# A change to a kernel

A Trainium2 kernel in Tile. Each change is traced through the code before it is run; then its result is given, and at the end why.

## The kernel

This version passes the check below. Parts that the changes do not touch are left out, as marked.

~~~python
from contextlib import ExitStack
import concourse.bass as bass
import concourse.tile as tile
from concourse import mybir
from concourse.bass import ds
from concourse._compat import with_exitstack
F32 = mybir.dt.float32
BF16 = mybir.dt.bfloat16
I32 = mybir.dt.int32
AF = mybir.ActivationFunctionType
OP = mybir.AluOpType
AX = mybir.AxisListType
ET = mybir.EngineType
P = 128
D = 128
H = 4
C = D // H
HW = C + 1
AW = H * HW
RW = AW + H
VW = RW + 1
T = 14
CE = P * T
S = T + 2
G = 4
LN_EPS = 1e-5
FAR = float(1 << 20)
LOW = -3e37
@with_exitstack
def gnn_kernel(ctx: ExitStack, tc: tile.TileContext, a: dict, out: bass.AP):
    nc = tc.nc
    N = out.shape[0]
    E = a["edge_attr_128"].shape[0]
    NCH = a["dst_rows"].shape[0]
    NB = -(-N // P)
    groups = [(c, min(G, NCH - c)) for c in range(0, NCH - G, G)]
    last = groups[-1][0] + groups[-1][1]
    groups += [(c, 1) for c in range(last, NCH)]
    group_of = {c: (g, c - g[0]) for g in groups for c in range(g[0], g[0] + g[1])}
    const = ctx.enter_context(tc.tile_pool(name="const", bufs=1))
    dram = ctx.enter_context(tc.tile_pool(name="dram", bufs=1, space=bass.MemoryType.DRAM))
    flag = const.tile([1, 1], I32, name="flag")
    n0i = const.tile([1, NCH + 1], I32, name="n0i")
    nc.sync.dma_start(n0i, a["n0_row"])
    srcs = const.tile([P, NCH, T], I32, name="srcs")
    rel = const.tile([P, NCH, T], F32, name="rel")
    same = const.tile([P, NCH, S], F32, name="same")
    lastf = const.tile([P, NCH, T], BF16, name="lastf")
    thru = const.tile([P, NCH, 2], F32, name="thru")
    nid = const.tile([P, NCH], F32, name="nid")
    khot = const.tile([P, NCH], F32, name="khot")
    pcol = const.tile([P, 1], F32, name="pcol")
    nc.sync.dma_start(pcol, a["c_col"])
    ones = const.tile([P, 1], F32, name="ones")
    nc.vector.memset(ones, 1.0)
    ident = const.tile([P, P], F32, name="ident")
    nc.sync.dma_start(ident, a["c_ident"])
    wlr = const.tile([P, 2, D], F32, name="wlr")
    nc.sync.dma_start(wlr[:, 0, :], a["L0_gnn_W_l"])
    nc.sync.dma_start(wlr[:, 1, :], a["L0_gnn_W_r"])
    xl_d = dram.tile([NB * P, D], F32, name="xl_d")
    x1_d = dram.tile([NB * P + P, D], F32, name="x1_d")
    with tc.tile_pool(name="pw", bufs=1) as pw, tc.tile_pool(name="pv", bufs=2) as pv, \
            tc.tile_pool(name="pp", bufs=2, space=bass.MemoryType.PSUM) as pp:
        dsth = pw.tile([P, NCH, S], I32, name="dsth")
        nc.scalar.dma_start(dsth, a["dst_halo"].rearrange("p (c s) -> p c s", s=S))
        n0b = pw.tile([P, 2, NCH + 1], I32, name="n0b")
        nc.scalar.dma_start(n0b[:, 0, :], a["n0_row"].to_broadcast([P, NCH + 1]))
        nc.scalar.dma_start(n0b[:, 1, :NCH], a["dl_row"].to_broadcast([P, NCH]))
        nc.scalar.dma_start(srcs, a["src_lay"].rearrange("p (c t) -> p c t", t=T))
        n0f = pw.tile([P, NCH + 1], F32, name="n0f")
        nc.vector.tensor_copy(n0f, n0b[:, 0, :])
        dlf = pw.tile([P, NCH], F32, name="dlf")
        nc.vector.tensor_copy(dlf, n0b[:, 1, :NCH])
        bad = pw.tile([P, 4], F32, name="bad")
        kd = pw.tile([P, NCH], F32, name="kd")
        nc.vector.tensor_sub(kd, n0f[:, 1:], n0f[:, :NCH])
        nc.vector.tensor_scalar(khot, kd, pcol, None, op0=OP.is_equal)
        nc.vector.tensor_scalar(nid, n0f[:, :NCH], pcol, None, op0=OP.add)
        odd = pw.tile([P, 3, NCH], F32, name="odd")
        nc.vector.tensor_scalar(odd[:, 0, :], kd, 1.0, None, op0=OP.is_lt)
        nc.vector.tensor_scalar(odd[:, 1, :], kd, float(P - 1), None, op0=OP.is_gt)
        nc.vector.tensor_tensor(odd[:, 2, :NCH - 1], dlf[:, :NCH - 1], n0f[:, 1:NCH], op=OP.is_gt)
        nc.vector.tensor_scalar(odd[:, 2, NCH - 1:], n0f[:, NCH - 2:NCH - 1], float(N - P), None,
                                op0=OP.is_gt)
        nc.vector.tensor_reduce(bad[:, 0:1], odd.rearrange("p k c -> p (k c)"), axis=AX.X, op=OP.max)
        dstf = pw.tile([P, NCH, S], F32, name="dstf")
        nc.vector.tensor_copy(dstf, dsth)
        down = pw.tile([P, NCH, S - 1], F32, name="down")
        nc.vector.tensor_tensor(down, dstf[:, :, :S - 1], dstf[:, :, 1:], op=OP.is_gt)
        nc.vector.tensor_reduce(bad[:, 1:2], down.rearrange("p c s -> p (c s)"), axis=AX.X, op=OP.max)
        nc.vector.tensor_max(bad[:, 2:3], bad[:, 0:1], bad[:, 1:2])
        pb = pp.tile([1, 1], F32, name="pb", bufs=1)
        nc.tensor.matmul(pb, bad[:, 2:3], ones, start=True, stop=True)
        nc.vector.tensor_scalar(flag, pb, 0.0, None, op0=OP.is_equal)
        nc.vector.memset(same[:, :, 0:1], 0.0)
        nc.vector.tensor_tensor(same[:, :, 1:], dstf[:, :, :S - 1], dstf[:, :, 1:], op=OP.is_equal)
        nc.vector.tensor_scalar(lastf, same[:, :, 2:], -1.0, 1.0, op0=OP.mult, op1=OP.add)
        nc.vector.tensor_sub(rel, dstf[:, :, 1:T + 1],
                             n0f[:, :NCH, None].to_broadcast([P, NCH, T]))
        nc.vector.tensor_tensor(thru[:, :, 0], dstf[:, :, 0], dstf[:, :, T], op=OP.is_equal)
        nc.vector.tensor_tensor(thru[:, :, 1], dstf[:, :, 1], dstf[:, :, T + 1], op=OP.is_equal)
        nc.vector.tensor_scalar(thru, thru, -1.0, -LOW, op0=OP.add, op1=OP.mult)
        XG = 7
        x_of = a["x_pad"][:NB * P, :].rearrange("(p g) d -> p g d", g=NB)
        xl_of = xl_d[:, :].rearrange("(p g) d -> p g d", g=NB)
        for b0 in range(0, NB, XG):
            n = min(XG, NB - b0)
            xt = pv.tile([P, XG, D], F32, name="xt", bufs=3)
            nc.sync.dma_start(xt[:, :n], x_of[:, b0:b0 + n, :])
            xs = pv.tile([P, XG, D], F32, name="xs", bufs=3)
            for j0 in range(0, n, 4):
                m = min(4, n - j0)
                pT = pp.tile([P, 4, P], F32, name="pT")
                for j in range(m):
                    nc.tensor.transpose(pT[:, j, :], xt[:, j0 + j, :], ident)
                xT = pv.tile([P, 4, P], F32, name="xT")
                nc.scalar.copy(xT[:, :m], pT[:, :m])
                pl = pp.tile([P, 4, D], F32, name="pl")
                for j in range(m):
                    nc.tensor.matmul(pl[:, j, :], xT[:, j, :], wlr[:, 0, :], start=True, stop=True)
                nc.vector.tensor_copy(xs[:, j0:j0 + m], pl[:, :m])
            nc.sync.dma_start(xl_of[:, b0:b0 + n, :], xs[:, :n])
    fits = nc.values_load(flag[0:1, 0:1], min_val=0, max_val=1)
    with tc.If(fits > 0) as cond:
        fast_path(tc, a, out, locals())
    with cond.Else():
        general_path(tc, a, out)
@with_exitstack
def fast_path(ctx: ExitStack, tc: tile.TileContext, a: dict, out: bass.AP, g: dict):
    nc = tc.nc
    N, E, NCH, groups, group_of = (g[k] for k in ("N", "E", "NCH", "groups", "group_of"))
    n0i, srcs, rel, same, lastf, thru, nid, khot, pcol, ident, wlr, xl_d, x1_d = (g[k] for k in (
        "n0i", "srcs", "rel", "same", "lastf", "thru", "nid", "khot", "pcol", "ident", "wlr",
        "xl_d", "x1_d"))
    ctx.enter_context(tc.manual_schedule())
    cp = ctx.enter_context(tc.tile_pool(name="fc", bufs=1))
    iota = cp.tile([P, 1, P], F32, name="iota")
    nc.sync.dma_start(iota[:, 0, :], a["c_iota"][:, :P].to_broadcast([P, P]))
    rows = {}
    for name in ("L0_gnn_bias", "L0_gnn_ln_gamma", "L0_gnn_ln_beta", "L1_gnn_b2"):
        rows[name] = cp.tile([P, 1, D], F32, name=name)
        nc.sync.dma_start(rows[name][:, 0, :], a[name].to_broadcast([P, D]))
    w12 = cp.tile([P, 2, D], F32, name="w12")
    nc.sync.dma_start(w12[:, 0, :], a["L1_gnn_W1"])
    nc.sync.dma_start(w12[:, 1, :], a["L1_gnn_W2"])
    b1 = cp.tile([P, 1], F32, name="b1")
    nc.sync.dma_start(b1, a["L1_gnn_b1"])
    att = cp.tile([P, 1], F32, name="att")
    nc.sync.dma_start(att, a["L0_gnn_att"])
    heads = cp.tile([P, H], F32, name="heads")
    nc.sync.dma_start(heads, a["c_heads"])
    attm = cp.tile([P, H], F32, name="attm")
    nc.vector.tensor_scalar(attm, heads, att, None, op0=OP.mult)
    eps = cp.tile([P, 1], F32, name="eps")
    nc.vector.memset(eps, LN_EPS)
    eps2 = cp.tile([P, 1], F32, name="eps2")
    x1w = cp.tile([P, NCH, D], F32, name="x1w")
    def first_node(c, most=N):
        return nc.values_load(n0i[0:1, c:c + 1], engines=[ET.SP], min_val=0, max_val=most)
    def gather(pool, table, c):
        got = pool.tile([P, T, D], F32, name="got", bufs=4)
        for t in range(T):
            nc.gpsimd.indirect_dma_start(
                out=got[:, t, :], out_offset=None, in_=table[:N, :],
                in_offset=bass.IndirectOffsetOnAxis(ap=srcs[:, c, t:t + 1], axis=0))
        return got
    nrel = cp.tile([P, NCH, T], BF16, name="nrel")
    nc.vector.tensor_scalar(nrel, rel, -1.0, -FAR, op0=OP.mult, op1=OP.max)
    def edge_by_node(od, c, t0, m):
        for t in range(t0, t0 + m):
            nc.scalar.activation(od[:, t, :], iota[:, 0, :], AF.Abs, bias=nrel[:, c, t:t + 1])
        nc.scalar.activation(od[:, t0:t0 + m, :], od[:, t0:t0 + m, :], AF.Relu, bias=1.0, scale=-1.0)
    def layernorm(w, of, n):
        st = w.tile([P, G, 6], F32, name="st")
        mv = w.tile([P, G, 2], F32, name="mv")
        for j in range(n):
            nc.vector.bn_stats(st[:, j, :], of[:, j, :])
            nc.vector.bn_aggr(mv[:, j, :], st[:, j, :])
        sd = w.tile([P, G], F32, name="sd")
        nc.scalar.activation(sd[:, :n], mv[:, :n, 1], AF.Sqrt, bias=eps)
        nc.vector.reciprocal(sd[:, :n], sd[:, :n])
        for j in range(n):
            nc.vector.tensor_scalar(of[:, j, :], of[:, j, :], mv[:, j, 0:1], sd[:, j:j + 1],
                                    op0=OP.subtract, op1=OP.mult)
    with tc.tile_pool(name="ew", bufs=2) as ew, \
            tc.tile_pool(name="ep", bufs=1, space=bass.MemoryType.PSUM) as ep:
        quads = [(t, min(4, T - t)) for t in range(0, T, 4)]
        pairs = [(c, min(2, NCH - c)) for c in range(0, NCH, 2)]
        keep = []
        for i in range(2):
            mask = ew.tile([P, H * S + 1], F32, name=f"mask{i}", bufs=1)
            nc.vector.memset(mask[:, H * S:], LOW)
            rf = ew.tile([H, P + 1], F32, name=f"rf{i}", bufs=1)
            nc.vector.memset(rf[:, 0:1], LOW)
            rb = ew.tile([H, P + 1], F32, name=f"rb{i}", bufs=1)
            nc.vector.memset(rb[:, P:], LOW)
            keep.append((mask, rf, rb))
        live = {}
        def put(name, c, tile_):
            live[name, c] = tile_
            return tile_
        def load0(c):
            row = put("row", c, ew.tile([P, CE], I32, name="row"))
            for t0, m in quads:
                nc.sync.dma_start(row[:, t0 * P:(t0 + m) * P],
                                  a["dst_rows"][c:c + 1, t0 * P:(t0 + m) * P].to_broadcast([P, m * P]))
            if c % 2 == 0:
                put("x", c, ew.tile([P, 2, D], F32, name="xg", bufs=5))
            nc.sync.dma_start(live["x", c - c % 2][:, c % 2, :], a["x_pad"][ds(first_node(c), P), :])
        def nodes1(c):
            pn = put("pn", c, ep.tile([P, 4, P], F32, name="pn"))
            nc.tensor.transpose(pn[:, 0, :], live["x", c - c % 2][:, c % 2, :], ident)
            xT = put("xT", c, ew.tile([P, P], F32, name="xT"))
            nc.scalar.copy(xT, pn[:, 0, :])
        def nodes2(c):
            pn, xT = live.pop(("pn", c)), live.pop(("xT", c))
            nc.tensor.matmul(pn[:, 1, :], wlr[:, 0, :], xT, start=True, stop=False)
            nc.tensor.matmul(pn[:, 1, :], wlr[:, 1, :], xT, start=False, stop=True)
            nc.tensor.matmul(pn[:, 2:4, :], xT, wlr, start=True, stop=True)
            lks = put("lks", c, ew.tile([P, P], F32, name="lks"))
            nc.scalar.mul(lks, pn[:, 1, :], 0.2)
            nc.vector.tensor_max(lks, pn[:, 1, :], lks)
            sr = put("sr", c, ew.tile([P, RW + H], F32, name="sr", bufs=4))
            hd = sr[:, :AW].rearrange("p (h c) -> p h c", h=H)
            nc.vector.memset(hd[:, :, C:], 1.0)
            parts = put("parts", c, ew.tile([P, 3, D], BF16, name="parts"))
            nc.scalar.copy(parts[:, 0, :], pn[:, 3, :])
            nc.scalar.copy(hd[:, :, :C], pn[:, 2, :].rearrange("p (h c) -> p h c", h=H))
            put("pn", c, pn)
        def parts2(c):
            parts = live["parts", c]
            r1 = put("r1", c, ew.tile([P, D], F32, name="r1"))
            nc.vector.tensor_sub(r1, live.pop(("pn", c))[:, 3, :], parts[:, 0, :])
            nc.scalar.copy(parts[:, 1, :], r1)
        def parts3(c):
            parts = live["parts", c]
            nc.vector.tensor_sub(parts[:, 2, :], live.pop(("r1", c)), parts[:, 1, :])
        def nodes3(c):
            pm = ep.tile([P, 4 * P], F32, name="pm", bufs=2)
            nc.tensor.matmul(pm[:, :H], live.pop(("lks", c)), attm, start=True, stop=True)
            nc.vector.tensor_copy(live["sr", c][:, AW:RW], pm[:, :H])
        def node_by_edge(c, q):
            if q == 0:
                put("odt", c, ew.tile([P, CE], BF16, name="odt"))
            t0, m = quads[q]
            nc.vector.tensor_scalar(live["odt", c][:, t0 * P:(t0 + m) * P],
                                    live["row", c][:, t0 * P:(t0 + m) * P], nid[:, c:c + 1], None,
                                    op0=OP.is_equal)
        def products(c, q):
            t0, m = quads[q]
            ph = put("ph", (c, q), ep.tile([P, 4 * P], F32, name="ph", bufs=3))
            parts, odt, got = live["parts", c], live["odt", c], live["got", c]
            for k in range(3):
                nc.tensor.matmul(ph[:, :m * P], parts[:, k, :], odt[:, t0 * P:(t0 + m) * P],
                                 start=(k == 0), stop=False)
            for t in range(m):
                nc.tensor.matmul(ph[:, t * P:(t + 1) * P], got[:, t0 + t, :], ident,
                                 start=False, stop=(t == m - 1))
        def leaky(c, q):
            t0, m = quads[q]
            ph = live.pop(("ph", (c, q)))
            lk = put("lk", (c, q), ew.tile([P, 4 * P], F32, name="lk", bufs=3))
            nc.scalar.mul(lk[:, :m * P], ph[:, :m * P], 0.2)
            nc.vector.tensor_max(lk[:, :m * P], ph[:, :m * P], lk[:, :m * P])
        def away(c, t0, t1):
            if t0 == 0:
                put("od", c, ew.tile([P, T, P], F32, name="od"))
            for t in range(t0, t1):
                nc.scalar.activation(live["od", c][:, t, :], iota[:, 0, :], AF.Abs,
                                     bias=nrel[:, c, t:t + 1])
        def edge_by_node0(c):
            od = live["od", c]
            nc.scalar.activation(od, od, AF.Relu, bias=1.0, scale=-1.0)
        def scores(c, q):
            t0, m = quads[q]
            if q == 0:
                put("sc", c, ep.tile([P, H, T], F32, name="sc"))
            lk = live.pop(("lk", (c, q)))
            for t in range(m):
                nc.tensor.matmul(live["sc", c][:, :, t0 + t], lk[:, t * P:(t + 1) * P], attm,
                                 start=True, stop=True)
        def scan(o, m, d):
            nc.vector.tensor_tensor_scan(o, m, d, LOW, op0=OP.add, op1=OP.max)
        def weights1(c):
            mask, rf, rb = keep[c % 2]
            s = put("s", c, ew.tile([P, H * S], F32, name="s"))
            sv = s.rearrange("p (h s) -> p h s", h=H)
            nc.vector.memset(sv[:, :, 0:S:S - 1], LOW)
            nc.vector.tensor_scalar(mask[:, :H * S].rearrange("p (h s) -> p h s", h=H),
                                    same[:, c, None, :].to_broadcast([P, H, S]), -1.0, -LOW,
                                    op0=OP.add, op1=OP.mult)
            nc.scalar.copy(sv[:, :, 1:T + 1], live.pop(("sc", c)))
            fwd = put("fwd", c, ew.tile([P, H * S], F32, name="fwd"))
            bwd = put("bwd", c, ew.tile([P, H * S], F32, name="bwd"))
            scan(fwd, mask[:, :H * S], s)
            scan(bwd[:, ::-1], mask[:, :0:-1], s[:, ::-1])
        def weights2(c):
            fwd, bwd = live["fwd", c], live["bwd", c]
            pt = put("pt", c, ep.tile([P, 4 * P], F32, name="pm", bufs=2)[:H].rearrange(
                "h (k p) -> h k p", k=4))
            for i in range(2):
                nc.tensor.transpose(pt[:, 2 + i, :], thru[:, c, i:i + 1].to_broadcast([P, H]), ident)
            nc.tensor.transpose(pt[:, 0, :], fwd[:, T::S], ident)
            nc.tensor.transpose(pt[:, 1, :], bwd[:, 1::S], ident)
            rm = put("rm", c, ew.tile([H, 2, P], F32, name="rm"))
            nc.scalar.copy(rm, pt[:, 2:4, :])
        def weights3(c):
            mask, rf, rb = keep[c % 2]
            pt, rm = live.pop(("pt", c)), live.pop(("rm", c))
            scan(rf[:, 1:], rm[:, 0, :], pt[:, 0, :])
            scan(rb[:, P - 1::-1], rm[:, 1, ::-1], pt[:, 1, ::-1])
        def weights4(c):
            mask, rf, rb = keep[c % 2]
            pm = put("pm", c, ep.tile([P, 4 * P], F32, name="pm", bufs=2))
            nc.tensor.transpose(pm[:, :H], rf[:, :P], ident[:H, :H])
            nc.tensor.transpose(pm[:, H:2 * H], rb[:, 1:], ident[:H, :H])
        def weights5(c):
            mask, rf, rb = keep[c % 2]
            pm, s, fwd, bwd = (live.pop((k, c)) for k in ("pm", "s", "fwd", "bwd"))
            sv = s.rearrange("p (h s) -> p h s", h=H)
            nc.vector.tensor_copy(sv[:, :, 0:S:S - 1],
                                  pm[:, :2 * H].rearrange("p (k h) -> p h k", h=H))
            scan(fwd, mask[:, :H * S], s)
            scan(bwd[:, ::-1], mask[:, :0:-1], fwd[:, ::-1])
            mv = bwd.rearrange("p (h s) -> p h s", h=H)[:, :, 1:T + 1]
            arg = ew.tile([P, H, T], F32, name="arg")
            nc.vector.tensor_sub(arg, sv[:, :, 1:T + 1], mv)
            v = put("val", c, ew.tile([P, T, VW], F32, name="val"))
            vh = v[:, :, :AW].rearrange("p t (h c) -> p t h c", h=H)
            nc.scalar.activation(vh[:, :, :, C], arg.rearrange("p h t -> p t h"), AF.Exp)
            nc.scalar.copy(v[:, :, RW], lastf[:, c, :])
            nc.vector.tensor_mul(v[:, :, AW:RW], mv.rearrange("p h t -> p t h"),
                                 lastf[:, c, :, None].to_broadcast([P, T, H]))
        def messages(c, q):
            t0, m = quads[q]
            vh = live["val", c][:, t0:t0 + m, :AW].rearrange("p t (h c) -> p t h c", h=H)
            nc.vector.tensor_mul(vh[:, :, :, :C],
                                 live["got", c][:, t0:t0 + m, :].rearrange("p t (h c) -> p t h c", h=H),
                                 vh[:, :, :, C:].to_broadcast([P, m, H, C]))
        def sums(c):
            ps = put("ps", c, ep.tile([P, VW], F32, name="ps"))
            v, od = live.pop(("val", c)), live.pop(("od", c))
            for t in range(T):
                nc.tensor.matmul(ps, od[:, t, :], v[:, t, :], start=(t == 0), stop=(t == T - 1))
        def merge1(c):
            ps, sr = live["ps", c], live["sr", c]
            none = ew.tile([P, 1], F32, name="none")
            nc.vector.tensor_scalar(none, ps[:, RW:], -1.0, -LOW, op0=OP.add, op1=OP.mult)
            nc.vector.tensor_scalar(sr[:, RW:], ps[:, AW:RW], none, None, op0=OP.add)
            rec = put("rec", c, ew.tile([P, RW], F32, name="rec"))
            nc.vector.tensor_max(rec[:, AW:], sr[:, AW:RW], sr[:, RW:])
            fall = put("fall", c, ew.tile([P, 2, H], F32, name="fall"))
            nc.vector.tensor_sub(fall, sr[:, AW:].rearrange("p (k h) -> p k h", h=H),
                                 rec[:, None, AW:].to_broadcast([P, 2, H]))
            nc.scalar.activation(fall, fall, AF.Exp)
        def merge2(c):
            ps, sr, rec, fall = (live.pop((k, c)) for k in ("ps", "sr", "rec", "fall"))
            part = ew.tile([P, H, HW], F32, name="part")
            rv = rec[:, :AW].rearrange("p (h c) -> p h c", h=H)
            nc.vector.tensor_mul(part, ps[:, :AW].rearrange("p (h c) -> p h c", h=H),
                                 fall[:, 1, :, None].to_broadcast([P, H, HW]))
            nc.vector.tensor_mul(rv, sr[:, :AW].rearrange("p (h c) -> p h c", h=H),
                                 fall[:, 0, :, None].to_broadcast([P, H, HW]))
            nc.vector.tensor_add(rv, rv, part)
            rd = ew.tile([P, H], F32, name="rd")
# ... lines 367 to 370 left out
        def carry(c):
            if c + 1 < NCH:
                pc = put("pc", c, ep.tile([P, 4 * P], F32, name="pm", bufs=2))
                nc.tensor.matmul(pc[0:1, :RW], khot[:, c:c + 1], live.pop(("rec", c)), start=True,
                                 stop=True)
                nc.vector.tensor_copy(live["sr", c + 1][0:1, :RW], live.pop(("pc", c))[0:1, :RW])
        def stats(k, i):
            c0, n = pairs[k]
            st = ew.tile([P, 2, 6], F32, name="st")
            mv = live["mv", k + i]
            for j in range(n):
                nc.vector.bn_stats(st[:, j, :], x1w[:, c0 + j, :])
                nc.vector.bn_aggr(mv[:, 2 * i + j, :], st[:, j, :])
        def norm(k, i):
            c0, n = pairs[k]
            mv, sd = live["mv", k + i], live["sd", k + i]
            for j in range(n):
                o = x1w[:, c0 + j, :]
                nc.vector.tensor_scalar(o, o, mv[:, 2 * i + j, 0:1], sd[:, 2 * i + j:2 * i + j + 1],
                                        op0=OP.subtract, op1=OP.mult)
        def both(k, name):
            c0, n = pairs[k]
            xb = ew.tile([P, 2, D], F32, name="xb")
            nc.vector.tensor_add(xb[:, :n], live["x", c0][:, :n], rows[name].to_broadcast([P, n, D]))
            return x1w[:, c0:c0 + n, :], xb[:, :n], n
        def new_mv(k):
            mv = put("mv", k, ew.tile([P, 4, 2], F32, name="mv"))
            nc.vector.memset(mv, 1.0)
        def norm1a(k):
            if k == 0:
                new_mv(k)
            o, xb, n = both(k, "L0_gnn_bias")
            nc.vector.tensor_add(o, o, xb)
            stats(k, 0)
        def roots(k):
            sd = put("sd", k, ew.tile([P, 4], F32, name="sd"))
            nc.scalar.activation(sd, live["mv", k][:, :, 1], AF.Sqrt, bias=eps)
            nc.scalar.activation(eps2, eps, AF.Exp)
            nc.vector.reciprocal(sd, sd)
        def norm1b(k):
            new_mv(k + 1)
            norm(k, 0)
            o, xb, n = both(k, "L0_gnn_ln_beta")
            nc.vector.tensor_mul(o, o, rows["L0_gnn_ln_gamma"].to_broadcast([P, n, D]))
            nc.vector.tensor_add(o, o, xb)
            stats(k, 1)
        def norm2(k):
            norm(k, 1)
            c0, n = pairs[k]
            for c in range(c0, c0 + n):
                nc.sync.dma_start(x1_d[ds(first_node(c), P), :], x1w[:, c, :])
        load0(0)
        load0(1)
        put("got", 0, gather(ew, xl_d, 0))
        nodes1(0)
        nodes2(0)
# ... lines 427 to 431 left out
        for c in range(NCH + 2):
# ... lines 433 to 436 left out
            if nxt:
                put("got", c + 1, gather(ew, xl_d, c + 1))
            if on:
                products(c, 0)
# ... lines 441 to 513 left out
    with tc.tile_pool(name="gw", bufs=2) as gw, \
            tc.tile_pool(name="gp", bufs=1, space=bass.MemoryType.PSUM) as gp:
        eas, gots, hs, ods = {}, {}, {}, {}
        def load1(c):
            ea = gw.tile([P, T, D], F32, name="ea", bufs=3)
            left = E - c * CE
            if left >= CE:
                nc.sync.dma_start(ea, a["edge_attr_128"][c * CE:(c + 1) * CE, :].rearrange(
                    "(p t) d -> p t d", t=T))
            else:
                full, more = left // T, left % T
                nc.vector.memset(ea, 0.0)
# ... lines 526 to 531 left out
        def edges1(c):
            ods[c] = gw.tile([P, T, P], F32, name="od")
            for t in range(0, T, 7):
                edge_by_node(ods[c], c, t, 7)
        def sums1(c):
            ea, got, od = eas.pop(c), gots.pop(c), ods.pop(c)
            ps = gp.tile([P, D], F32, name="ps", bufs=2)
            for t in range(T):
                nc.tensor.matmul(ps, od[:, t, :], ea[:, t, :], start=(t == 0), stop=False)
                nc.tensor.matmul(ps, od[:, t, :], got[:, t, :], start=False, stop=(t == T - 1))
            grp, j = group_of[c]
            if j == 0:
                hs[grp] = gw.tile([P, G, D], F32, name="h")
# ... lines 545 to 548 left out
            if c + 1 < NCH:
                ns = gw.tile([P, D], F32, name="ns")
                nc.scalar.copy(ns, ps)
                pc = gp.tile([1, D], F32, name="pc", bufs=2)
# ... lines 553 to 556 left out
        def finish1(grp):
            c0, n = grp
            h, x1 = hs.pop(grp), x1w[:, c0:c0 + n, :]
            pT = gp.tile([P, G, P], F32, name="pT")
            for j in range(n):
                nc.tensor.transpose(pT[:, j, :], h[:, j, :], ident)
            hT = gw.tile([P, G, P], F32, name="hT")
            nc.scalar.copy(hT[:, :n], pT[:, :n])
            pu = gp.tile([P, G, P], F32, name="pu")
            nc.tensor.matmul(pu[:, :n], w12[:, 0, :], hT[:, :n], start=True, stop=True)
            z = gw.tile([P, G, P], F32, name="z")
# ... lines 568 to 570 left out
            po = gp.tile([P, G, D], F32, name="po")
# ... lines 572 to 574 left out
            y = gw.tile([P, G, D], F32, name="y")
            nc.vector.tensor_add(y[:, :n], po[:, :n], x1)
            layernorm(gw, y, n)
            for j in range(n):
# ... lines 579 to 581 left out
                else:
                    rows_i = gw.tile([P, 1], I32, name="rows_i", bufs=1)
                    nc.vector.tensor_copy(rows_i, nid[:, c:c + 1])
                    nc.gpsimd.indirect_dma_start(
                        out=out[:, :], out_offset=bass.IndirectOffsetOnAxis(ap=rows_i[:, 0:1], axis=0),
                        in_=y[:, j, :], in_offset=None, bounds_check=N - 1, oob_is_err=False)
        load1(0)
        load1(1)
# ... lines 590 to 599 left out
def general_path(ctx: ExitStack, tc: tile.TileContext, a: dict, out: bass.AP):
    nc = tc.nc
    T, U, LOW = 4, 16, -1e38
    CE, SW = P * T, AW + D
    N = out.shape[0]
    E = a["edge_attr_128"].shape[0]
    NB = -(-N // P)
    NCH = -(-E // CE)
    K = -(-NCH // P)
    assert E >= CE and NB <= P and K * P <= 512
    VMAX = NB * NCH
    VROWS = -(-(VMAX + U) // 512) * 512
    G = 7
    groups = [(b, min(G, NB - b)) for b in range(0, NB, G)]
    const = ctx.enter_context(tc.tile_pool(name="const", bufs=1))
    state = ctx.enter_context(tc.tile_pool(name="state", bufs=1))
    dram = ctx.enter_context(tc.tile_pool(name="dram", bufs=1, space=bass.MemoryType.DRAM))
    xl_d = dram.tile([NB * P, D], F32, name="xl_d")
    xr_d = dram.tile([(NB + 1) * P, D], F32, name="xr_d")
    x1_d = dram.tile([NB * P, D], F32, name="x1_d")
    tbl_d = dram.tile([1, VROWS * 4], I32, name="tbl_d")
    ident = const.tile([P, P], F32, name="ident")
    nc.sync.dma_start(ident, a["c_ident"])
    identb = const.tile([P, P], BF16, name="identb")
    nc.vector.tensor_copy(identb, ident)
    iota = const.tile([P, 512], F32, name="iota")
    nc.sync.dma_start(iota, a["c_iota"].to_broadcast([P, 512]))
    first = const.tile([P, NB + 1], F32, name="first")
    nc.sync.dma_start(first, a["c_first"].to_broadcast([P, NB + 1]))
    pcol = const.tile([P, 1], F32, name="pcol")
    nc.sync.dma_start(pcol, a["c_col"])
    nid = const.tile([P, NB + 1], F32, name="nid")
    nc.vector.tensor_scalar(nid, first, pcol, None, op0=OP.add)
    wl = const.tile([P, D], F32, name="wl")
    wr = const.tile([P, D], F32, name="wr")
    w1 = const.tile([P, D], F32, name="w1")
    w2 = const.tile([P, D], F32, name="w2")
# ... lines 637 to 639 left out
    for name in ("L0_gnn_bias", "L0_gnn_ln_gamma", "L0_gnn_ln_beta", "L1_gnn_b2"):
        rows[name] = const.tile([P, 1, D], F32, name=name)
        nc.sync.dma_start(rows[name][:, 0, :], a[name].to_broadcast([P, D]))
    b1 = const.tile([P, 1], F32, name="b1")
    nc.sync.dma_start(b1, a["L1_gnn_b1"])
    att = const.tile([P, 1], F32, name="att")
    nc.sync.dma_start(att, a["L0_gnn_att"])
    heads = const.tile([P, H], F32, name="heads")
    nc.sync.dma_start(heads, a["c_heads"])
    attm = const.tile([P, H], F32, name="attm")
    nc.vector.tensor_scalar(attm, heads, att, None, op0=OP.mult)
    attb = const.tile([P, H, P], F32, name="attb")
    for h in range(H):
        nc.vector.tensor_copy(attb[:, h, :], attm[:, h:h + 1].to_broadcast([P, P]))
    eps = const.tile([P, 1], F32, name="eps")
    nc.vector.memset(eps, LN_EPS)
    acc = state.tile([P, NB + 1, SW], F32, name="acc")
    mx = state.tile([P, NB + 1, H], F32, name="mx")
    vis = state.tile([1, 1], I32, name="vis")
# ... lines 659 to 661 left out
    def rows_of(t, b, n):
        return t[b * P:(b + n) * P, :].rearrange("(g p) d -> p g d", p=P)
    with tc.tile_pool(name="vw", bufs=1) as vw, \
            tc.tile_pool(name="vp", bufs=1, space=bass.MemoryType.PSUM) as vp:
        dd = vw.tile([P, K, CE], I32, name="dd")
        nc.vector.memset(dd[:, K - 1, :], -1)
        for k in range(K):
            n = min(P, NCH - k * P)
            nc.sync.dma_start(dd[:n, k, :], a["dst_pad"][:, k * P * CE:(k * P + n) * CE].rearrange(
                "o (c e) -> (o c) e", e=CE))
        ends = vw.tile([P, 2, K], F32, name="ends")
        nc.vector.tensor_reduce(ends[:, 1, :], dd, axis=AX.X, op=OP.max)
        none = vw.tile([P, K, CE], F32, name="none")
        nc.vector.tensor_scalar(none, dd, 0.0, FAR, op0=OP.is_lt, op1=OP.mult)
        nc.vector.tensor_add(none, none, dd)
        nc.vector.tensor_reduce(ends[:, 0, :], none, axis=AX.X, op=OP.min)
        spread = []
        for s in range(2):
            ps = vp.tile([P, K * P], F32, name=f"ends{s}")
# ... lines 681 to 685 left out
        lim = vw.tile([P, 2], F32, name="lim")
        nc.vector.tensor_scalar(lim[:, 1:2], pcol, float(P), None, op0=OP.mult)
        nc.vector.tensor_scalar(lim[:, 0:1], lim[:, 1:2], float(P - 1), None, op0=OP.add)
        ov = vw.tile([P, K * P], F32, name="ov")
        ov2 = vw.tile([P, K * P], F32, name="ov2")
# ... lines 691 to 693 left out
        blk = vw.tile([P, 5], F32, name="blk")
        lo, hi, cnt, end, beg = (blk[:NB, i:i + 1] for i in range(5))
        nc.vector.scalar_tensor_tensor(ov2[:NB], iota[:NB, :K * P], -FAR, ov[:NB],
                                       op0=OP.add, op1=OP.mult)
        nc.vector.tensor_reduce(lo, ov2[:NB], axis=AX.X, op=OP.min)
        nc.vector.tensor_scalar(lo, lo, FAR, None, op0=OP.add)
        nc.vector.scalar_tensor_tensor(ov2[:NB], iota[:NB, :K * P], 1.0, ov[:NB],
                                       op0=OP.add, op1=OP.mult)
        nc.vector.tensor_reduce(hi, ov2[:NB], axis=AX.X, op=OP.max)
        nc.vector.tensor_sub(cnt, hi, lo)
        nc.vector.tensor_scalar(cnt, cnt, 0.0, None, op0=OP.max)
        upto = vw.tile([P, P], F32, name="upto")
        nc.vector.tensor_scalar(upto, iota[:, :P], pcol, None, op0=OP.is_ge)
        pe = vp.tile([P, 2], F32, name="pe")
# ... lines 708 to 710 left out
        wt = vw.tile([P, 2], F32, name="wt")
        nc.vector.tensor_sub(wt[:NB, 0:1], lo, beg)
        nc.vector.memset(wt[:, 1:2], 1.0)
        pt = vp.tile([1, 2], F32, name="pt")
        nc.tensor.matmul(pt[0:1, 0:1], cnt, wt[:NB, 1:2], start=True, stop=True)
        nc.vector.tensor_copy(vis, pt[0:1, 0:1])
        place = vw.tile([P, 512], F32, name="place")
        nc.vector.tensor_copy(place, iota)
        nv = nc.values_load(vis[0:1, 0:1], min_val=0, max_val=VMAX)
        with tc.For_i(0, nv + U, 512) as v0:
            past = vw.tile([P, 512], F32, name="past")
            here = vw.tile([P, 512], F32, name="here")
# ... lines 723 to 725 left out
            pc = vp.tile([1, 512], F32, name="pc")
            pb = vp.tile([1, 512], F32, name="pb")
            nc.tensor.matmul(pc, wt[:NB, 0:1], here[:NB], start=True, stop=True)
            nc.tensor.matmul(pb, wt[:NB, 1:2], past[:NB], start=True, stop=True)
            ch = vw.tile([1, 512], F32, name="ch")
            nc.vector.tensor_add(ch, pc, place[0:1])
            nc.vector.tensor_scalar(ch, ch, float(NCH - 1), float(CE), op0=OP.min, op1=OP.mult)
            row = vw.tile([1, 512, 4], I32, name="row")
            nc.vector.tensor_copy(row[:, :, 0], ch)
            nc.vector.tensor_scalar(row[:, :, 1], ch, float(E - CE), None, op0=OP.min)
            nc.vector.tensor_scalar(row[:, :, 2], pb, float(P), None, op0=OP.mult)
            nc.vector.tensor_copy(row[:, :, 3], pb)
            nc.sync.dma_start(tbl_d[0:1, ds(v0 * 4, 2048)], row.rearrange("o v f -> o (v f)"))
            nc.vector.tensor_scalar(place, place, 512.0, None, op0=OP.add)
    with tc.tile_pool(name="aw", bufs=2) as aw, \
            tc.tile_pool(name="ap", bufs=1, space=bass.MemoryType.PSUM) as ap:
        zero = const.tile([P, D], F32, name="zero")
        nc.vector.memset(zero, 0.0)
        nc.sync.dma_start(xr_d[NB * P:(NB + 1) * P, :], zero)
        for b0 in range(0, NB, 4):
            n = min(4, NB - b0)
            xt = aw.tile([P, 4, D], F32, name="xt", bufs=3)
            nc.sync.dma_start(xt[:, :n], rows_of(a["x_pad"], b0, n))
            pT = ap.tile([P, 4, P], F32, name="pT", bufs=2)
            for j in range(n):
                nc.tensor.transpose(pT[:, j, :], xt[:, j, :], ident)
            xT = aw.tile([P, 4, P], F32, name="xT")
            nc.scalar.copy(xT[:, :n], pT[:, :n])
            pl = ap.tile([P, 4, D], F32, name="pl", bufs=2)
            pr = ap.tile([P, 4, D], F32, name="pr")
# ... lines 756 to 758 left out
            ph = ap.tile([P, 4, P], F32, name="ph", bufs=2)
            nc.tensor.matmul(ph[:, :n], wl, xT[:, :n], start=True, stop=False)
            nc.tensor.matmul(ph[:, :n], wr, xT[:, :n], start=False, stop=True)
            xls = aw.tile([P, 4, D], F32, name="xls")
            xrs = aw.tile([P, 4, D], F32, name="xrs")
# ... lines 764 to 771 left out
            s02 = aw.tile([P, 4, P], F32, name="s02")
            nc.scalar.mul(s02[:, :n], ph[:, :n], 0.2)
            lk = aw.tile([P, 4, P], F32, name="lk")
            nc.vector.tensor_max(lk[:, :n], ph[:, :n], s02[:, :n])
            pm = ap.tile([P, 4, H], F32, name="pm")
# ... lines 777 to 779 left out
    def visit_loop(body):
        with tc.tile_pool(name="ew", bufs=3) as ew, \
                tc.tile_pool(name="ep", bufs=1, space=bass.MemoryType.PSUM) as ep:
            n_visits = nc.values_load(vis[0:1, 0:1], min_val=0, max_val=VMAX)
            with tc.For_i(0, n_visits, U) as i:
                cur = ew.tile([1, 4 * U], I32, name="cur", bufs=1)
                nc.sync.dma_start(cur, tbl_d[0:1, ds(i * 4, 4 * U)])
                for u in range(U):
                    body(ew, ep, cur, u)
    def load(cur, u, f, engine, most):
        return nc.values_load(cur[0:1, 4 * u + f:4 * u + f + 1], engines=[engine],
                              min_val=0, max_val=most)
    def edges_of(ew, table, row):
        src = ew.tile([P, T], I32, name="src", bufs=4)
        dst = ew.tile([P, T], I32, name="dst", bufs=4)
        for t, name in ((src, "src_pad"), (dst, "dst_pad")):
            nc.sync.dma_start(t, a[name][0:1, ds(row, CE)].rearrange("o (p t) -> (o p) t", t=T))
        got = ew.tile([P, T, D], F32, name="got", bufs=4)
        for t in range(T):
            nc.gpsimd.indirect_dma_start(
                out=got[:, t, :], out_offset=None, in_=table[:, :],
                in_offset=bass.IndirectOffsetOnAxis(ap=src[:, t:t + 1], axis=0))
        return dst, got
    def edge_by_node(ew, dst, blk):
        rel = ew.tile([P, T], F32, name="rel")
        nc.vector.tensor_scalar(rel, dst, first[:, ds(blk, 1)], None, op0=OP.subtract)
        sel = ew.tile([P, T, P], F32, name="sel")
        for t in range(T):
            nc.vector.tensor_scalar(sel[:, t, :], iota[:, :P], rel[:, t:t + 1], None, op0=OP.is_equal)
        return sel
    def visit0(ew, ep, cur, u):
# ... lines 811 to 815 left out
        dstb = ew.tile([P, CE], I32, name="dstb")
        nc.sync.dma_start(dstb, a["dst_pad"][0:1, ds(row, CE)].to_broadcast([P, CE]))
        xr = ew.tile([P, D], F32, name="xr")
        nc.sync.dma_start(xr, xr_d[ds(brow, P), :])
        val = ew.tile([P, T, SW], F32, name="val", bufs=4)
# ... lines 821 to 823 left out
        selT = ew.tile([P, T, P], F32, name="selT")
        off = ew.tile([P, T * P], BF16, name="off")
# ... lines 826 to 829 left out
        ph = ep.tile([P, CE], F32, name="ph", bufs=2)
# ... lines 831 to 834 left out
        s02 = ew.tile([P, CE], F32, name="s02")
        nc.scalar.mul(s02, ph, 0.2)
        lk = ew.tile([P, CE], F32, name="lk")
        nc.vector.tensor_max(lk, ph, s02)
        red = ew.tile([P, H], F32, name="red")
        for h in range(H):
            pm = ep.tile([P, CE], F32, name="pm", bufs=3)
            nc.tensor.matmul(pm, attb[:, h, :], lk, start=True, stop=False)
            nc.tensor.matmul(pm, identb, off, start=False, stop=True)
            nc.vector.tensor_reduce(red[:, h:h + 1], pm, axis=AX.X, op=OP.max)
        old = mx[:, ds(blk, 1), :].rearrange("p o h -> p (o h)")
        new = ew.tile([P, H], F32, name="new")
        neg = ew.tile([P, H], F32, name="neg")
        fall = ew.tile([P, H], F32, name="fall")
# ... lines 849 to 852 left out
        keep = ew.tile([P, H], F32, name="keep")
        nc.scalar.activation(keep, fall, AF.Exp)
        pw = ep.tile([P, T, H], F32, name="pw")
# ... lines 856 to 858 left out
        arg = ew.tile([P, T, H], F32, name="arg")
        nc.vector.tensor_scalar(arg, pw, 0.0, None, op0=OP.min)
        wgt = ew.tile([P, T, H], F32, name="wgt")
        nc.scalar.activation(wgt, arg, AF.Exp)
# ... lines 863 to 867 left out
        ps = ep.tile([P, SW], F32, name="ps")
# ... lines 869 to 875 left out
    def layernorm(w, to, of, n):
        st = w.tile([P, G, 6], F32, name="st")
        mv = w.tile([P, G, 2], F32, name="mv")
        for j in range(n):
            nc.vector.bn_stats(st[:, j, :], of[:, j, :])
            nc.vector.bn_aggr(mv[:, j, :], st[:, j, :])
        sd = w.tile([P, G], F32, name="sd")
        nc.scalar.activation(sd[:, :n], mv[:, :n, 1], AF.Sqrt, bias=eps)
        nc.vector.reciprocal(sd[:, :n], sd[:, :n])
        for j in range(n):
            nc.vector.tensor_scalar(to[:, j, :], of[:, j, :], mv[:, j, 0:1], sd[:, j:j + 1],
                                    op0=OP.subtract, op1=OP.mult)
    with tc.tile_pool(name="fw", bufs=2) as fw:
        for b0, n in groups:
            xt = fw.tile([P, G, D], F32, name="xt", bufs=3)
            nc.sync.dma_start(xt[:, :n], rows_of(a["x_pad"], b0, n))
            sums = acc[:, b0:b0 + n, :AW].rearrange("p b (h c) -> p b h c", h=H)
            rd = fw.tile([P, G, H], F32, name="rd")
            nc.vector.reciprocal(rd[:, :n], acc[:, b0:b0 + n, C:AW:HW])
            o = fw.tile([P, G, D], F32, name="o")
            nc.vector.tensor_mul(o[:, :n].rearrange("p b (h c) -> p b h c", h=H), sums[:, :, :, :C],
                                 rd[:, :n, :, None].to_broadcast([P, n, H, C]))
            xb = fw.tile([P, G, D], F32, name="xb")
            nc.gpsimd.tensor_add(xb[:, :n], xt[:, :n], rows["L0_gnn_bias"].to_broadcast([P, n, D]))
            nc.vector.tensor_add(o[:, :n], o[:, :n], xb[:, :n])
            y = fw.tile([P, G, D], F32, name="y")
            layernorm(fw, y, o, n)
            xb2 = fw.tile([P, G, D], F32, name="xb2")
# ... lines 904 to 909 left out
    def visit1(ew, ep, cur, u):
        row = load(cur, u, 0, ET.SP, (NCH - 1) * CE)
        blk = load(cur, u, 3, ET.DVE, NB)
        dst, got = edges_of(ew, x1_d, row)
        sel = edge_by_node(ew, dst, blk)
        ps = ep.tile([P, D], F32, name="ps", bufs=3)
        for t in range(T):
            nc.tensor.matmul(ps, sel[:, t, :], got[:, t, :], start=(t == 0), stop=(t == T - 1))
        mine = acc[:, ds(blk, 1), AW:].rearrange("p o s -> p (o s)")
        nc.vector.tensor_add(mine, mine, ps)
    visit_loop(visit1)
    with tc.tile_pool(name="gw", bufs=2) as gw, \
            tc.tile_pool(name="gp", bufs=2, space=bass.MemoryType.PSUM) as gp:
        for b0, n in groups:
            x1 = acc[:, b0:b0 + n, :D]
            h = gw.tile([P, G, D], F32, name="h")
            nc.vector.scalar_tensor_tensor(h[:, :n], x1, 2.0, acc[:, b0:b0 + n, AW:],
                                           op0=OP.mult, op1=OP.add)
            xb = gw.tile([P, G, D], F32, name="xb")
            nc.gpsimd.tensor_add(xb[:, :n], x1, rows["L1_gnn_b2"].to_broadcast([P, n, D]))
            y = gw.tile([P, G, D], F32, name="y")
            for j0 in range(0, n, 4):
                m = min(4, n - j0)
                pT = gp.tile([P, 4, P], F32, name="pT")
                for j in range(m):
                    nc.tensor.transpose(pT[:, j, :], h[:, j0 + j, :], ident)
                hT = gw.tile([P, 4, P], F32, name="hT")
                nc.scalar.copy(hT[:, :m], pT[:, :m])
                pu = gp.tile([P, 4, P], F32, name="pu")
                nc.tensor.matmul(pu[:, :m], w1, hT[:, :m], start=True, stop=True)
                z = gw.tile([P, 4, P], F32, name="z")
# ... lines 941 to 943 left out
                po = gp.tile([P, 4, D], F32, name="po")
# ... lines 945 to 947 left out
            layernorm(gw, y, y, n)
            full = min(n, N // P - b0)
            if full:
                nc.sync.dma_start(rows_of(out, b0, full), y[:, :full])
# ... lines 952 to 954 left out
def inputs_of(inputs):
# ... lines 956 to 961 left out
    cut = (nch - 1) * gce
    got = {
        "x_pad": np.concatenate([x, np.zeros((nb * P + P - n, D), x.dtype)]),
        "src_pad": np.concatenate([src[:cut], np.zeros(tail, src.dtype), src[cut:]])[None],
# ... lines 966 to 970 left out
    for k in ("L0_gnn_W_l", "L0_gnn_W_r", "L1_gnn_W1", "L1_gnn_W2"):
        got[k] = np.ascontiguousarray(inputs[k])
    for k in ("L0_gnn_bias", "L0_gnn_ln_gamma", "L0_gnn_ln_beta", "L1_gnn_b2"):
        got[k] = np.ascontiguousarray(inputs[k]).reshape(1, D)
    fast = -(-e // CE)
    more = fast * CE - e
    src2 = np.concatenate([src, np.zeros(more, src.dtype)]).reshape(fast, P, T)
    dst2 = np.concatenate([dst, np.full(more, int(FAR), dst.dtype)]).reshape(fast, CE)
    got["src_lay"] = np.ascontiguousarray(src2.transpose(1, 0, 2)).reshape(P, -1)
    ends = np.concatenate([np.full((fast, 1), -1, dst.dtype), dst2,
                           np.full((fast, 1), int(FAR), dst.dtype)], axis=1)
    got["dst_halo"] = np.concatenate([ends[:, None, p * T:p * T + S] for p in range(P)], axis=1)
    got["dst_halo"] = np.ascontiguousarray(got["dst_halo"].transpose(1, 0, 2)).reshape(P, -1)
    got["dst_rows"] = np.ascontiguousarray(dst2.reshape(fast, P, T).transpose(0, 2, 1)).reshape(fast, -1)
    got["n0_row"] = np.concatenate([np.zeros(1, dst.dtype), dst2[1:, 0], np.full(1, n, dst.dtype)])[None]
    got["dl_row"] = np.ascontiguousarray(dst2[:, -1])[None]
    got["c_ident"] = np.eye(P, dtype=np.float32)
    got["c_iota"] = np.arange(512, dtype=np.float32)[None]
    got["c_first"] = np.arange(0, (nb + 1) * P, P, dtype=np.float32)[None]
    got["c_col"] = np.arange(P, dtype=np.float32)[:, None]
    got["c_heads"] = np.kron(np.eye(H), np.ones((C, 1))).astype(np.float32)
    return got, n
def build(arrays, n):
    import concourse.bacc as bacc
    nc = bacc.Bacc("TRN2", target_bir_lowering=False, num_devices=1)
    args = {k: nc.dram_tensor(f"in_{k}", v.shape, mybir.dt.from_np(v.dtype), kind="ExternalInput").ap()
            for k, v in arrays.items()}
    out = nc.dram_tensor("out_0", (n, D), F32, kind="ExternalOutput").ap()
    with tile.TileContext(nc) as tc:
        gnn_kernel(tc, args, out)
    return nc
def kernel(**inputs):
    from concourse.bass_utils import run_bass_kernel_spmd
    arrays, n = inputs_of(inputs)
    nc = build(arrays, n)
    r = run_bass_kernel_spmd(nc, [{f"in_{k}": v for k, v in arrays.items()}], core_ids=[0])
    return r.results[0]["out_0"]
~~~

## The check

Each version is built for the chip and then run in the instruction-level simulator with its race detector on. The run must end, and the outputs must be finite and agree with the reference within bounds. A version can fail by a data race, a semaphore race, a deadlock, NaN or inf, wrong values, a read of memory that it has not written, or a refusal by the build. The simulator fills memory that was never written with NaN and refuses most reads of bytes that still belong to an earlier tile. Tile gives a tile its slot at its first write; tiles of one tag take their slots in the order in which the code first writes them, while other ready work may be reordered; a deadlock over slots is found when the kernel is built.

## Change 1, to the kernel above

~~~diff
--- before.py
+++ after.py
@@ -160,10 +160,13 @@
         return nc.values_load(n0i[0:1, c:c + 1], engines=[ET.SP], min_val=0, max_val=most)
     def gather(pool, table, c):
         got = pool.tile([P, T, D], F32, name="got", bufs=4)
+        n = min(P, -(-(E - c * CE) // T))
+        if n < P:
+            nc.vector.memset(got[n // 32 * 32:], 0.0)
         for t in range(T):
             nc.gpsimd.indirect_dma_start(
-                out=got[:, t, :], out_offset=None, in_=table[:N, :],
-                in_offset=bass.IndirectOffsetOnAxis(ap=srcs[:, c, t:t + 1], axis=0))
+                out=got[:n, t, :], out_offset=None, in_=table[:N, :],
+                in_offset=bass.IndirectOffsetOnAxis(ap=srcs[:n, c, t:t + 1], axis=0))
         return got
     nrel = cp.tile([P, NCH, T], BF16, name="nrel")
     nc.vector.tensor_scalar(nrel, rel, -1.0, -FAR, op0=OP.mult, op1=OP.max)
~~~

### Trace

1. The diff has one hunk, inside `gather` of `fast_path`.
- It adds `n = min(P, -(-(E - c * CE) // T))`, the number of partitions of chunk c that hold a real edge.
- For n < P it adds a VectorE `memset(got[n // 32 * 32:], 0.0)` on the tile of tag `got` (`[P, T, D]` fp32, bufs=4).
- The T = 14 indirect DMAs write `got[:n, t, :]` with indices `srcs[:n, c, t:t + 1]`. No PSUM bank, pool size or explicit semaphore changes.

2. Is `E` defined here, and is n right? `fast_path` unpacks `N, E, NCH, groups, group_of` from `g` before `gather`. `src2` is shaped `(fast, P, T)`, so edge `c*1792 + p*14 + t` sits at partition p, column t. With `fast = -(-e // CE)`, chunks 0 to NCH-2 have at least 1792 edges left, so n = 128 and nothing changes. For the last chunk left is 1 to 1792. As an example, left = 500 gives n = 36: partition 35 holds edges 490 to 503, of which 490 to 499 are real. Every real edge has p < n. E itself is not printed.

3. Who writes every byte of `got` in the last chunk? The memset covers partitions `n // 32 * 32` to 127, all T x D. The DMAs cover 0 to n-1 for each t. Since `n // 32 * 32 <= n`, the union is all 128 partitions. In the example, 32 to 127 and 0 to 35 overlap on 32 to 35. The full-tile readers `got[:, t0 + t, :]` in `products`, `messages` and `sums1` meet no unwritten bytes.

4. Is the overlap ordered? The memset and the DMAs write the same tile, and the memset is traced first. Tile tracks write-after-write on a tile and emits the semaphore, so the gathered rows land over the zeros. The memset is also the first write, so it takes the slot and waits for the release of the tile four allocations back.

5. Can that wait block VectorE for ever? `put("got", c + 1, gather(ew, xl_d, c + 1))` is issued in trip c. For the last chunk L the memset needs the slot of `got` L-4 released. Its VectorE reader is `messages(L-4, q)`. The memset is issued in trip L-1, and under `manual_schedule` a later `messages(L-4)` would form a cycle. The loop runs `range(NCH + 2)`, which gives a pipeline lag of about two trips, so `messages(L-4)` falls by trip L-2, ahead of the memset on the VectorE queue. The exact placement is in lines 441 to 513, left out. In the second phase the reader of `got` is the TensorE loop of `sums1`; the gather call there and its driving loop (590 to 599) are left out. `load1(0)`, `load1(1)` show a lead of two chunks for `ea` only; the lead of `got` is in the lines left out.

6. Is the memset operand legal? It is VectorE on SBUF fp32, starting at partition 0, 32, 64 or 96. The spans are 128, 96, 64 and 32 partitions. Starts 0, 64 and 96 give aligned halves or quadrants. Start 32 with 96 partitions arises only for n from 32 to 63, that is left from 435 to 882. Whether an engine operand may run from partition 32 to 127 the Trainium skill does not say; it states only that partitions come from dim 0. This stays open and depends on the unprinted E. The memset has no SBUF input, so the two-input quadrant hang does not apply to it or its neighbours.

7. Is the shortened DMA legal? Output and index both have n partitions from 0. The Trainium skill, "DMA: Bandwidth & Descriptors", describes GpSimd-issued transfers of 100 and 127 partitions, though for direct copies. An indirect gather with n = 1 is a corner not covered, needing left <= 14.

8. Do values change? Padded edges earlier gathered row 0; partitions n and up now hold 0.0. Their dst is `FAR`. In `node_by_edge` the `is_equal` against `nid` gives 0, so `ph` is 0, the score is 0, `same` groups them only with other `FAR` edges, and Exp of a non-positive argument is finite. `nrel` is about `-FAR`, so `Relu(1 - |iota + nrel|)` is 0 and `od` removes them in `sums` and `sums1`. Zero times finite values adds nothing.

9. Weighing: coverage, ordering and values close on printed lines. The riskiest new access is the memset overlapping the gather, closed by its being traced before the `indirect_dma_start` loop on the same tile. The remaining risk is a build refusal of a 96-partition operand at partition 32, possible only for one range of E, then a slot cycle in unprinted lines. The forecast is a pass.

Verdict before the run: it passes the check (chance of passing: 72 in 100).

### Result

The version passed the check. It also gave the right result on a Trainium2 chip.

## Why change 1 passed

A near version read memory that it had not written, or went out of bounds:

~~~text
RuntimeError: Attempt to read data for sbuf tensor got_27995 (id: 3115) accessed memory that's potentially conflicting with
  - got_27012 (line 162, id: 3007)
~~~

From that version to this one:

~~~diff
--- before.py
+++ after.py
@@ -161,5 +161,7 @@
     def gather(pool, table, c):
         got = pool.tile([P, T, D], F32, name="got", bufs=4)
-        n = min(P, -(-(E - c * CE) // T)) if NCH > 4 else P
+        n = min(P, -(-(E - c * CE) // T))
+        if n < P:
+            nc.vector.memset(got[n // 32 * 32:], 0.0)
         for t in range(T):
             nc.gpsimd.indirect_dma_start(
~~~

The weak spot is the last chunk, where `n < P` and the gathers write only `got[:n, t, :]`, while `products` (`got[:, t0 + t, :]`), `messages` and `sums1` (`got[:, t, :]`) still read all 128 partitions. The checker's rule is that most reads of bytes still belonging to an earlier tile are refused, these included, even where `od` multiplies them by zero afterwards.

`nc.vector.memset(got[n // 32 * 32:], 0.0)` closes this. Its start never exceeds n, so memset and gathers together cover all partitions. It is traced before the gathers on the same tile, so the real rows land over the zeros where the two overlap. The zeroed edges carry dst `FAR`, and `od` drops them from the sums.

The near version has no memset. Its message names `got_27995` against `got_27012`, two `got` tiles: with `bufs=4` the last chunk reuses a slot, and partitions n to 127 still held the earlier gather. The message does not name the reader; it is likely the matmul in `products`. That failure also shows `NCH > 4` and `n < P` for these inputs, so the memset is live. The unchanged kernel was protected by gathering all 128 partitions, its padded indices fetching row 0. What the near version does on a chip: not run.

The trace in hindsight. Step 3 decided it, by showing that memset and gathers cover all partitions; step 4 gave their order. 

Step 5 rested on left-out lines and guessed "a pipeline lag of about two trips" from `range(NCH + 2)`. The result settles that no slot cycle forms for this NCH.

Step 6's doubt is settled only for this E: the build and the chip accepted whichever start partition it gives. E is not printed, so a 96-partition memset from partition 32 (n from 32 to 63) may be not run. Step 7's shortened indirect gather works for this n; whether n = 1 was exercised is not shown.

To carry over. When a gather into a rotating tile is cut to `[:n]` partitions while its readers still take all 128, check that an earlier write to the same tile covers partitions n to 127 across every column, and that it is traced before the gather where the two overlap.
